# ScalarE waits at the start of each attention round in the loop over the middle heads

A Trainium2 kernel in raw Bass, reviewed for correctness before it was run.

## The reference

~~~python
import numpy as np
import jax
import jax.numpy as jnp
def _softmax(x, axis=-1):
    return jax.nn.softmax(x, axis=axis)
def _gelu(x):
    return jax.nn.gelu(x, approximate=True)
def _silu(x):
    return jax.nn.silu(x)
def _sigmoid(x):
    return jax.nn.sigmoid(x)
def _layernorm(x, axis=-1, eps=1e-5):
    m = jnp.mean(x, axis=axis, keepdims=True)
    v = jnp.var(x, axis=axis, keepdims=True)
    return (x - m) / jnp.sqrt(v + eps)
def _scatter_add(tgt, idx, src, axis=0):
    return tgt.at[idx].add(src)
def _segment_sum(src, seg, n):
    return jax.ops.segment_sum(src, seg, n)
kernel_name = 'mk_adj_preln_d2_adj_512_eabbc8'
def setup_inputs(seed: int = 0):
    np.random.seed(seed)
    _w = jnp.asarray
    def _rec_inputs():
        import jax
        import jax.numpy as jnp
        _gk = jax.random.key(seed)
        x = -0.0005207 + 1.001 * jax.random.normal(jax.random.fold_in(_gk, 1), (3327, 512), jnp.float32)
        _a = jax.random.bernoulli(jax.random.fold_in(_gk, 2), 0.00240457, (3327, 3327))
        adj = _a.astype(jnp.int32)
        return x, adj
    x, adj = _rec_inputs()
    def _L0_gnn_setup():
        import jax, jax.numpy as jnp
        import numpy as np
        ALPHA = 0.2
        NEG_INF = -9000000000000000.0
        N, IN_F, H, OUT_F = (4096, 512, 4, 128)
        key = jax.random.key(seed)
        ks = jax.random.split(key, 6)
        x = jax.random.normal(ks[0], (N, IN_F), dtype=jnp.float32)
        adj = jax.random.randint(ks[1], (N, N), 0, 2, dtype=jnp.int32)
        M = jax.random.uniform(ks[2], (N, N), dtype=jnp.float32)
        W = jax.random.normal(ks[3], (IN_F, H * OUT_F), dtype=jnp.float32) * (1.414 * (2.0 / (IN_F + H * OUT_F)) ** 0.5)
        a_self = jax.random.normal(ks[4], (1, H, OUT_F), dtype=jnp.float32) * 0.1
        a_neighs = jax.random.normal(ks[5], (1, H, OUT_F), dtype=jnp.float32) * 0.1
        return {'x': x, 'adj': adj, 'M': M, 'W': W, 'a_self': a_self, 'a_neighs': a_neighs}
    _L0_gnn_all = _L0_gnn_setup()
    _L0_gnn_in = {k: v for k, v in _L0_gnn_all.items() if k in ('W', 'a_self', 'a_neighs', )}
    del _L0_gnn_all
    def _L1_gnn_setup():
        import jax, jax.numpy as jnp
        import numpy as np
        key = jax.random.key(seed)
        kX, kA, k1, k2, k3, k4 = jax.random.split(key, 6)
        N, Cin, Cout = (8192, 512, 512)
        X = jax.random.normal(kX, (N, Cin), dtype=jnp.float32)
        A = jax.random.randint(kA, (N, N), 0, 2, dtype=jnp.int32)
        bound = 1.0 / np.sqrt(Cin)
        W_nb = jax.random.uniform(k1, (Cout, Cin), jnp.float32, -bound, bound)
        b_nb = jax.random.uniform(k2, (Cout,), jnp.float32, -bound, bound)
        W_line = jax.random.uniform(k3, (Cout, Cin), jnp.float32, -bound, bound)
        b_line = jax.random.uniform(k4, (Cout,), jnp.float32, -bound, bound)
        return {'X': X, 'A': A, 'W_nb': W_nb, 'b_nb': b_nb, 'W_line': W_line, 'b_line': b_line, 'neibor_num': 64}
    _L1_gnn_all = _L1_gnn_setup()
    _L1_gnn_in = {k: v for k, v in _L1_gnn_all.items() if k in ('W_nb', 'b_nb', 'W_line', 'b_line', )}
    del _L1_gnn_all
    return {
        "x": x,
        "adj": adj,
        "L0_gnn_W": _L0_gnn_in["W"],
        "L0_gnn_a_self": _L0_gnn_in["a_self"],
        "L0_gnn_a_neighs": _L0_gnn_in["a_neighs"],
        "L1_gnn_W_nb": _L1_gnn_in["W_nb"],
        "L1_gnn_b_nb": _L1_gnn_in["b_nb"],
        "L1_gnn_W_line": _L1_gnn_in["W_line"],
        "L1_gnn_b_line": _L1_gnn_in["b_line"],
    }
def reference(x, adj, L0_gnn_W, L0_gnn_a_self, L0_gnn_a_neighs, L1_gnn_W_nb, L1_gnn_b_nb, L1_gnn_W_line, L1_gnn_b_line):
    import jax
    import jax.numpy as jnp
    def _L0_gnn_ref(x, adj, M, W, a_self, a_neighs):
        import jax, jax.numpy as jnp
        import numpy as np
        ALPHA = 0.2
        NEG_INF = -9000000000000000.0
        N, IN_F, H, OUT_F = (4096, 512, 4, 128)
        h = (x @ W).reshape(-1, H, OUT_F)
        attn_s = jnp.sum(h * a_self, axis=-1)
        attn_n = jnp.sum(h * a_neighs, axis=-1)
        scores = attn_s.T[:, :, None] + attn_n.T[:, None, :]
        scores = scores * M[None, :, :]
        scores = jnp.where(scores >= 0, scores, ALPHA * scores)
        scores = jnp.where(adj[None, :, :] > 0, scores, NEG_INF)
        attention = jax.nn.softmax(scores, axis=-1)
        h_prime = jnp.einsum('hij,jhf->ihf', attention, h)
        return h_prime.reshape(-1, H * OUT_F)
    def _L1_gnn_ref(X, A, W_nb, b_nb, W_line, b_line, neibor_num):
        import jax, jax.numpy as jnp
        import numpy as np
        Ab = A > 0
        keep = Ab & (jnp.cumsum(Ab.astype(jnp.int32), axis=1) <= neibor_num)
        cnt = keep.sum(axis=1, keepdims=True).astype(X.dtype)
        nb_sum = keep.astype(X.dtype) @ X
        nb_mean = nb_sum / jnp.maximum(cnt, 1.0)
        xj = jax.nn.leaky_relu(nb_mean @ W_nb.T + b_nb)
        xi = jax.nn.leaky_relu(X @ W_line.T + b_line)
        return xi + jnp.where(cnt > 0, xj, jnp.zeros((), X.dtype))
    h = jnp.maximum(_layernorm(x, axis=-1), 0.0)
    x = x + _L0_gnn_ref(h, adj, adj, L0_gnn_W, L0_gnn_a_self, L0_gnn_a_neighs)
    h = jnp.maximum(_layernorm(x, axis=-1), 0.0)
    x = x + _L1_gnn_ref(h, adj, L1_gnn_W_nb, L1_gnn_b_nb, L1_gnn_W_line, L1_gnn_b_line, 64)
    return x
_drawn_inputs = setup_inputs
def setup_inputs(seed=0):
    import zlib
    import numpy as np
    out = dict(_drawn_inputs(seed))
    spreads = {}
    factors = {'L1_gnn_b_nb': 4.181, 'L1_gnn_b_line': 3.827}
    for name, (base, spread) in spreads.items():
        noise = np.random.default_rng([zlib.crc32(name.encode()), seed]).standard_normal(out[name].shape)
        drawn = base * np.exp(spread * noise) if base else spread * noise
        out[name] = jnp.asarray(drawn.astype(out[name].dtype))
    for name, factor in factors.items():
        out[name] = (out[name] * factor).astype(out[name].dtype)
    return out
~~~

## The kernel before

This version passed the check below.

Parts that the change does not touch are left out, as marked.

~~~python
from contextlib import ExitStack
import concourse.bass as bass
from concourse import mybir
F32 = mybir.dt.float32
F16 = mybir.dt.float16
BF16 = mybir.dt.bfloat16
I32 = mybir.dt.int32
U16 = mybir.dt.uint16
U8 = mybir.dt.uint8
ALU = mybir.AluOpType
ACT = mybir.ActivationFunctionType
AX_X = mybir.AxisListType.X
ds = bass.ds
def gnn_two_layers(nc, x, adj, W, a_self, a_neighs, W_nb, b_nb, W_line, b_line, out):
    N, C = x.shape
    P = 128
    Q = -(-N // (2 * P))
    NT = 2 * Q
    NP = NT * P
    LAST = N // 2 - (Q - 1) * P
    KT = C // P
    H, FH = a_self.shape[1], a_self.shape[2]
    FA = FH + 1
    CW = Q * P
    NEIGH = 64
    ALPHA = 0.2
    SLOPE = 0.01
    EPS = 1e-5
    EDGE = 192
    KEEP = 64.0
    XS = 2048.0
    WS = 256.0
    YS = 128.0
    U_TOP = 100.0
    HALVES = 16
    HB = [7, 6]
    HS = [0, HB[0]]
    HC = [(0, HB[0] * 2 * P), (HB[0] * 2 * P, N)]
    UNITS_A = NT
    UNITS = 2 * NT
    assert sum(HB) == Q and H * FH == C == 512 and N % 2 == 1
    ROWS = [(0, LAST // 16 * 16), (LAST // 16 * 16, LAST)]
    NR = len(ROWS)
    r_dram = nc.dram_tensor("r_rows", [H * NT, P], F32, kind="Internal").ap()
    r_flat = r_dram.rearrange("(a t) p -> a (t p)", a=1)
    z_dram = nc.dram_tensor("z_rows", [NP, C], F32, kind="Internal").ap()
    def node_rows(m, i, s, c0, c1, a=0, b=P):
        if isinstance(i, int):
            first = 2 * P * i + s + 2 * a
            return m[first:first + 2 * (b - a) - 1:2, c0:c1]
        rows = m[s:s + 2 * P * (Q - s) - 1:2, c0:c1].rearrange("(q m) c -> q m c", m=P)
        return rows[ds(i, 1)].rearrange("q m c -> (q m) c")
    def nxt(i, s):
        return (i, 1) if s == 0 else (i + 1, 0)
    def prv(i, s):
        return (i, 0) if s == 1 else (i - 1, 1)
    def has_nxt2(i):
        return not (isinstance(i, int) and i == Q - 1)
    with ExitStack() as ctx:
        def sb(name, shape, dt):
            return ctx.enter_context(nc.sbuf_tensor(name, shape, dt))
        def sem(name):
            return ctx.enter_context(nc.semaphore(name))
        adjT = sb("adjT", [P, Q, NP, 2], U8)
        adjT16 = adjT[:, :, :, :].rearrange("p q n b -> p q (n b)").bitcast(U16)
        slots = sb("slots", [P, H + 1, NT, FA], F32)
        flat_slots = slots[:, :, :, :].rearrange("p s t f -> p s (t f)")
        work = sb("work", [P, 6 * CW], F32)
        aux = sb("aux", [P, 6 * C], F32)
        def view(region, at, *shape, dt=F32):
            per = {F32: 1, I32: 1, F16: 2, U8: 4, BF16: 2}[dt]
            n = 1
            for k in shape:
                n *= k
            v = region[:, at:at + -(-n // per)].bitcast(dt)[:, 0:n]
            names = "abcd"[:len(shape)]
            return v.rearrange(f"p ({' '.join(names)}) -> p {' '.join(names)}", **dict(zip(names, shape)))
        adj_i = view(flat_slots[:, 0, :], 0, NP, dt=I32)
        W_raw = view(work, 0, KT, C)
        a_raw = work[0:2 * H, KT * C:KT * C + P]
        wT_a = view(flat_slots[:, H - 1, :], 0, H, C)
        r_T = aux[0:H * NT, NP // 4:NP // 4 + P]
        hsum16 = view(work, 3 * CW, 2, KT, P, dt=F16)
        adj8_a = view(work, 4 * CW - NP // 4, NP, dt=U8)
        W16 = view(work, 4 * CW, 2, KT, C, dt=F16)
        hsum = view(work, 4 * CW + KT * C, C)
        R = view(work, 0, 2, CW)
        q = view(work, 2 * CW, 2, CW)
        Pt = view(work, 4 * CW, 2, CW)
        adj8_b = view(aux, 0, NP, dt=U8)
        w_nb_raw = view(aux, 2 * C, KT, C)
        w_line_raw = [view(aux, 0, KT, C // 2), view(work, 0, KT, C // 2)]
        w_nb16 = view(aux, 2 * C, KT * KT, 2, P, dt=F16)
        w_line16 = [view(aux, 0, KT * KT // 2, 2, P, dt=F16), view(work, 0, KT * KT // 2, 2, P, dt=F16)]
        def w_raw(w, k, o):
            if w == 0:
                return w_nb_raw[:, o, k * P:(k + 1) * P]
            return w_line_raw[k // 2][:, o, k % 2 * P:(k % 2 + 1) * P]
        def w_part(w, part, k):
            if w == 0:
                return w_nb16[:, k:KT * KT:KT, part, :]
            return w_line16[k // 2][:, k % 2:KT * KT // 2:2, part, :]
        c_adj = view(work, 2 * CW, NP, dt=I32)
        c_keep8 = view(work, 2 * CW + NP, NP, dt=U8)
        count = view(flat_slots[:, H, :], 0, NP + 4, dt=U8)
        x_c2 = [view(work, 2 * C, C), view(work, CW, C)]
        bline = view(work, CW + C, C)
        hn_c2 = view(work, 2 * CW, 2, C)
        hT16_c2 = view(work, 2 * CW + 2 * C, 2, 2, C, dt=F16)
        zt, zl, zo = (view(work, 4 * CW + 2 * C * k, 2, C) for k in range(3))
        T_BANK, Y_BANK, Z_BANK = (2, 5), (3, 7), (4, 6)
        xb = view(aux, 0, 2, C)
        hn_a = view(aux, 2 * C, 2, C)
        hT16_a = view(aux, 4 * C, 2, 2, C, dt=F16)
        keep16 = view(work, 0, 2, NT, P, dt=F16)
        zin, dt_, dl, do = (view(work, NP + 2 * C * k, 2, C) for k in range(4))
        bnb = view(work, NP + 8 * C, C)
        y16 = slots[:, :, :, 0:FH].bitcast(F16).rearrange("p s t (a f) -> p s t a f", a=2)
        hmean = sb("hmean", [P, C], F32)
        aT = sb("aT", [P, 2 * H], F32)
        wa16 = sb("wa16", [P, 2, KT, 2 * H], F16)
        ident = sb("ident", [P, P], F32)
        ident_b = sb("ident_b", [P, P], BF16)
        ones = sb("ones", [P, P], F32)
        eps = sb("eps", [P, 1], F32)
        cap = sb("cap", [P, 1], F32)
        stats = sb("stats", [P, 2, 6], F32)
        both = sb("both", [P, 2, 2], F32)
        gap = sb("gap", [P, 2, 2], F32)
        cvar = sb("cvar", [P, 2], F32)
        std = sb("std", [P, 2], F32)
        rstd = sb("rstd", [P, 2], F32)
        nbias = sb("nbias", [P, 2], F32)
        sn = sb("sn", [P, 2 * H, NT], F32)
        cnt2 = sb("cnt2", [P, NT, 2], F32)
        rcnt = sb("rcnt", [P, NT], F32)
        top = sb("top", [P, H + 1], F32)
        topa = sb("topa", [P, H + 1], F32)
        Fj = sb("Fj", [P, H, NT], F32)
        r_i = sb("r_i", [P, H, NT], F32)
        Kj = sb("Kj", [P, H, NT], F32)
        nKj = r_i
        flag = sb("flag", [P, 1], I32)
        empty = sb("empty", [P, NT], F32)
        some = sb("some", [P, NT], F32)
        den = sb("den", [P, Q], F32)
        spare = sb("spare", [P, 1], F32)
        spare_a = sb("spare_a", [P, 1], F32)
        ps = ctx.enter_context(nc.psum_tensor("ps", [P, 8, C], F32))
        psb = ps[:, :, :].bitcast(BF16)
        psw = ps[:, :, :].bitcast(U16)
        TPB = 3
        NB = -(-Q // TPB)
        SHARED = NB - 3
        NRB = -(-CW // C)
        BANKS = [[2, 3, 4, 0, 1], [5, 6, 7, 0, 1]]
        OWN = 3
        def acc(c, m):
            return ps[:, BANKS[c][m // TPB], (m % TPB) * FA:(m % TPB + 1) * FA]
        def tile_of(a, L):
            return a[:, 0:H, ds(L, 1), 0:FH].rearrange("p h a f -> p h (a f)")
        def by_head(v):
            return v.rearrange("p (h f) -> p h f", h=H)
        s_x = [sem(f"x_loaded{s}") for s in range(2)]
        s_adj = [sem(f"adj_half{s}_loaded") for s in range(2)]
        s_w0 = sem("w0_loaded")
        s_av = sem("a_loaded")
        s_const = sem("consts_set")
        s_xpad = sem("x_pad_row_zeroed")
        s_apad = sem("adj_pad_rows_zeroed")
        s_cpad = sem("adj8_b_pad_column_zeroed")
        s_bn = sem("bn_stats_done")
        s_gap = sem("mean_gap_done")
        s_gap2 = sem("mean_gap_squared")
        s_mv = sem("variance_done")
        s_std = sem("std_done")
        s_rstd = sem("rstd_done")
        s_coef = sem("ln_coefs_done")
        s_hn = sem("hn_done")
        s_ones = sem("ones_columns_set")
        s_hs0 = sem("hsum_zeroed")
        s_hsum = sem("hsum_added")
        s_at = sem("a_transposed")
        s_atc = sem("aT_copied")
        s_wt0 = sem("w0_transposed")
        s_wt0c = [sem("w0T_first_heads_copied"), sem("w0T_last_heads_copied")]
        s_wa = sem("wa_product_done")
        s_wh = sem("w_high_done")
        s_wl16 = sem("w_and_wa_parts_done")
        s_cast = sem("adj_half_cast")
        s_xT = sem("x_transposed")
        s_hi = sem("hT_high_done")
        s_lo = sem("hT_low_done")
        s_mm = sem("h_product_done")
        s_hev = sem("h_copied")
        s_g = sem("adj_half_transposed")
        s_gev = sem("adj_half_copied")
        s_top = sem("tops_done")
        s_topa = sem("tops_all_done")
        s_nd1 = sem("u_added")
        s_nd = sem("shifted_scores_done")
        s_exp = sem("exps_done")
        s_nk = sem("minus_k_done")
        s_rb = sem("r_rows_broadcast")
        s_rbc = sem("r_rows_copied")
        s_rt = sem("r_transposed")
        s_rtc = sem("rT_copied")
        s_rout = sem("r_stored")
        s_R = [sem(f"R_loaded{c}") for c in range(2)]
        s_cn = sem("count_steps_done")
        s_ctop = sem("count_top_done")
        s_ctopa = sem("count_top_all_done")
        s_flag = sem("flag_done")
        s_hst = sem("hsum_transposed")
        s_hsh = sem("hsum_high_done")
        s_hsl = sem("hsum_low_done")
        s_hm = sem("hmean_product_done")
        s_hmc = sem("hmean_done")
        s_q = sem("q_ready")
        s_p = sem("p_ready")
        s_pe = sem("p_consumed")
        s_den = sem("den_done")
        s_rden = sem("rden_done")
        s_ev = sem("own_bank_copied")
        s_evs = sem("shared_bank_copied")
        c_adjs = sem("c1_adj_loaded")
        c_pad = sem("c1_pad_zeroed")
        c_zero = sem("c1_zeros_set")
        c_scan = sem("c1_scan_done")
        c_dif = sem("c1_difference_done")
        c_keep = sem("c1_keep_done")
        c_g = sem("c1_half_transposed")
        c_gev = sem("c1_half_copied")
        s_wnb = sem("w_nb_loaded")
        s_wl = [sem(f"w_line_half{k}_loaded") for k in range(2)]
        s_bl = sem("b_line_loaded")
        s_bnb = sem("b_nb_loaded")
        s_wt = sem("w_transposed")
        s_wtc = [sem("wT_high_done"), sem("wT_low_done")]
        s_x2 = [sem(f"x_again_loaded{s}") for s in range(2)]
        s_xo = sem("x_added")
        s_x1 = sem("x1_done")
        s_z = sem("z_product_done")
        s_yz = sem("y_product_done")
        s_yhi = sem("y_high_done")
        s_ylo = sem("y_low_done")
        s_zt = sem("z_biased")
        s_zl = sem("z_leaky")
        s_zo = sem("z_done")
        s_zs = [sem(f"z_stored{s}") for s in range(2)]
        s_k16 = sem("keep16_done")
        s_nb = sem("neighbour_sums_done")
        s_dt = sem("mean_biased")
        s_dl = sem("mean_leaky")
        s_do = sem("out_tile_done")
        s_zin = [sem(f"z_loaded{s}") for s in range(2)]
        s_out = [sem(f"out_stored{s}") for s in range(2)]
        LN_A = NT
        def ln_buffers(base, s):
            if base == 0:
                return hn_a[:, s, :], hT16_a[:, s, :, :], ps[:, s, :]
            return hn_c2[:, s, :], hT16_c2[:, s, :, :], ps[:, T_BANK[s], :]
        LATE = Q - 4
        W_ROWS = [(0, k) for k in range(KT)] + [(1, k) for k in range(KT)]
        def w_row_at(c, t):
            g = t - 2 * LATE + (KT + 2) * c
            return g if 0 <= t - 2 * LATE and g < (KT + 2 if c == 0 else 2 * KT) else None
        def w_bank(g):
            return 5 + g % 3 if g < KT + 2 else 2 + g - (KT + 2)
        STEPS = H * 2 * NT
        def in_pairs(eng, body, stop=Q, peel=1):
            end = stop - peel if stop == Q else stop
            for i in range(peel):
                for s in range(2):
                    body(i, s, i == 0 and s == 0, False)
            with eng.Fori(peel, end) as i:
                for s in range(2):
                    body(i, s, False, False)
            for i in range(end, stop):
                for s in range(2):
                    body(i, s, False, i == Q - 1 and s == 1)
        def early(i):
            return isinstance(i, int) and i == 0
        def is_last(i, s):
            return isinstance(i, int) and i == Q - 1 and s == 1
        def loaded(i, s):
            return HALVES * (Q - 1 + NR) if is_last(i, s) else i * HALVES + HALVES
# ... lines 288 to 388 left out
        def _(pool):
            nc.gpsimd.memset(ident[:, :], 0.0).then_inc(s_const, 1)
            nc.gpsimd.memset(ones[:, :], 1.0).then_inc(s_const, 1)
            nc.gpsimd.memset(eps[:, :], EPS).then_inc(s_const, 1)
            nc.gpsimd.memset(cap[:, :], float(NEIGH)).then_inc(s_const, 1)
            nc.gpsimd.memset(adj8_a[:, N:NP], 0).then_inc(s_const, 1)
# ... lines 395 to 398 left out
            nc.gpsimd.tensor_copy(ident_b[:, :], ident[:, :]).then_inc(s_const, 1)
            nc.gpsimd.memset(hsum, 0.0).then_inc(s_hs0, 1)
            pool.wait_ge(s_hs0, 1)
            pool.wait_ge(s_wa, 1)
            nc.gpsimd.memset(slots[:, 1:H + 1, :, FH:FA], 1.0).then_inc(s_ones, 1)
            def sum_h(i, s, first, last):
                pool.wait_ge(s_hn, i * 2 + s + 1)
                if not first:
                    pool.wait_ge(s_hsum, i * 2 + s)
                nc.gpsimd.tensor_tensor(hsum, hsum, hn_a[:, s, :], ALU.add).then_inc(s_hsum, 1)
            in_pairs(pool, sum_h, stop=Q - 1)
            pool.wait_ge(s_hsum, NT - 2)
            nc.gpsimd.memset(xb[P - 32:P, 1, :], 0.0).then_inc(s_xpad, 1)
            pool.wait_ge(s_xpad, 1)
            sum_h(Q - 1, 0, False, False)
            sum_h(Q - 1, 1, False, True)
            pool.wait_ge(s_hsum, NT)
            nc.gpsimd.memset(adj8_b[:, N:NP], 0).then_inc(s_cpad, 1)
            pool.wait_ge(s_top, 1)
            nc.gpsimd.partition_all_reduce(topa[:, 0:H], top[:, 0:H], P, bass.bass_isa.ReduceOp.max) \
              .then_inc(s_topa, 1)
            pool.wait_ge(s_topa, 1)
            for g, (c0, c1) in enumerate(HC):
                pool.wait_ge(s_cast, UNITS - 3 + g)
                nc.gpsimd.memset(adj_i[P - 32:P, c0:c1], 0).then_inc(s_apad, 1)
                pool.wait_ge(s_apad, g + 1)
            pool.wait_ge(s_ctop, 1)
            nc.gpsimd.partition_all_reduce(topa[:, H:H + 1], top[:, H:H + 1], P, bass.bass_isa.ReduceOp.max) \
              .then_inc(s_ctopa, 1)
            def add_x(i, s):
                pool.wait_ge(s_x2[s], loaded(i, s))
                o = tile_of(slots, i + s * Q)
                nc.gpsimd.tensor_tensor(o, by_head(x_c2[s]), o, ALU.add).then_inc(s_xo, 1)
            pool.wait_ge(s_ev, (2 * H - 1) * OWN)
            pool.wait_ge(s_evs, (2 * H - 1) * SHARED)
            add_x(0, 0)
            pool.wait_ge(s_flag, 1)
            many = pool.value_load(flag[0:1, 0:1], min_val=0, max_val=1)
            with pool.If(many > 0):
                pool.wait_ge(c_scan, NT - 1)
                nc.gpsimd.memset(c_adj[P - 32:P, :], 0).then_inc(c_pad, 1)
                pool.wait_ge(c_gev, UNITS)
            def add_z(i, s):
                pool.wait_ge(s_zl, i * 2 + s + 1)
                if not early(i):
                    pool.wait_ge(s_zs[s], i * HALVES)
                nc.gpsimd.tensor_tensor(by_head(zo[:, s, :]), by_head(zl[:, s, :]), tile_of(slots, i + s * Q),
                                        ALU.add).then_inc(s_zo, 1)
            def stage_c2(i, s, first, last):
                if has_nxt2(i) and not is_last(*nxt(i, s)) and not (isinstance(i, int) and i == Q - 2 and s == 1):
                    add_x(*nxt(i + 1, s))
                if not first:
                    add_z(*prv(i, s))
            pool.wait_ge(s_ev, (2 * H - 1) * OWN + 1)
            add_x(0, 1)
            add_x(1, 0)
            pool.wait_ge(s_ev, 2 * H * OWN)
            pool.wait_ge(s_evs, 2 * H * SHARED)
            in_pairs(pool, stage_c2, peel=2)
            add_z(Q - 1, 1)
        @block.scalar
        def _(act):
            def std_(i, s, base):
                act.wait_ge(s_mv, i * 2 + s + (base + 1))
                nc.scalar.activation(std[:, s:s + 1], cvar[:, s:s + 1], ACT.Sqrt, bias=eps[:, 0:1],
                                     scale=1.0 / C).then_inc(s_std, 1)
            def relu(i, s, base, src, semaphores):
                t = i * 2 + s
                act.wait_ge(s_coef, t + (base + 1))
                if not early(i):
                    for sm, v in semaphores:
                        act.wait_ge(sm, t + (v - 1))
                nc.scalar.activation(by_head(ln_buffers(base, s)[0]), src(i, s), ACT.Relu, bias=nbias[:, s:s + 1],
                                     scale=rstd[:, s:s + 1]).then_inc(s_hn, 1)
            def cast(i, g, b, dst):
                u = i * 2 + g + b * UNITS_A
                c0, c1 = HC[g]
                if is_last(i, b):
                    act.wait_ge(s_adj[g], HALVES * (2 * Q - 1 + NR))
                else:
                    act.wait_ge(s_adj[g], i * HALVES + (b * Q + 1) * HALVES)
                if b or not early(i):
                    act.wait_ge(s_g, u - 1)
                nc.scalar.activation(dst[:, c0:c1], adj_i[:, c0:c1], ACT.Copy, scale=float(EDGE),
                                     accum_out=cnt2[:, ds(i + b * Q, 1), g]).then_inc(s_cast, 1)
            def hT_high(i, s, base):
                t = i * 2 + s
                act.wait_ge(s_xT, t + (base + 1))
                if not early(i):
                    act.wait_ge(s_mm if base == 0 else s_yz, t - 1)
                _, hT16, bank = ln_buffers(base, s)
                nc.scalar.activation(hT16[:, 0, :], bank, ACT.Copy, scale=XS).then_inc(s_hi, 1)
            def x_src(i, s):
                return by_head(xb[:, s, :])
            a_used = [(s_xT, 0), (s_hsum, 0)]
            def stage_a(i, s, first, last):
                hT_high(i, s, 0)
                if not last:
                    relu(*nxt(i, s), 0, x_src, a_used)
                cast(i, s, 0, adj8_a)
                if has_nxt2(i):
                    std_(i + 1, s, 0)
            act.wait_ge(s_const, 7)
            std_(0, 0, 0)
            relu(0, 0, 0, x_src, a_used)
            act.wait_ge(s_w0, HALVES)
            nc.scalar.activation(W16[:, 0, :, :], W_raw, ACT.Copy, scale=WS).then_inc(s_wh, 1)
            for h in range(H // 2, H):
                act.wait_ge(s_wt0, h + 1)
                nc.scalar.activation(wT_a[:, h, :], ps[:, 4 + h, :], ACT.Copy).then_inc(s_wt0c[1], 1)
            std_(0, 1, 0)
            in_pairs(act, stage_a, peel=2)
            act.wait_ge(s_hst, 1)
            nc.scalar.activation(hsum16[:, 0, :, :], ps[:, 0, :].rearrange("p (k n) -> p k n", k=KT), ACT.Copy,
                                 scale=XS / N).then_inc(s_hsh, 1)
            act.wait_ge(s_nd, 2)
            nc.scalar.activation(r_i[:, :, :], r_i[:, :, :], ACT.Exp, scale=1.0 - ALPHA).then_inc(s_exp, 1)
            nc.scalar.activation(Kj[:, :, :], Fj[:, :, :], ACT.Exp, scale=ALPHA).then_inc(s_exp, 1)
            act.wait_ge(s_exp, 2)
            nc.scalar.activation(Fj[:, :, :], Fj[:, :, :], ACT.Exp).then_inc(s_exp, 1)
            act.wait_ge(s_hm, 1)
            nc.scalar.activation(hmean[:, :], ps[:, 2, :], ACT.Copy, scale=1.0 / (XS * WS)).then_inc(s_hmc, 1)
            for b in range(NRB):
                act.wait_ge(s_rb, b + 1)
                n = min(C, CW - b * C)
                nc.scalar.activation(R[:, 0, b * C:b * C + n], ps[:, 4 + b, 0:n], ACT.Copy).then_inc(s_rbc, 1)
            act.wait_ge(s_nk, 1)
            act.wait_ge(s_exp, 3)
            act.wait_ge(s_g, UNITS_A)
            act.wait_ge(s_cpad, 1)
            def q_step(h, c, i, s, first=False):
                L = i + s * Q
                if not first:
                    act.wait_ge(s_p, h * (2 * NT) + i * 2 + (c * NT + s - 1))
                nc.scalar.activation(q[:, s, :], R[:, c, :], ACT.Relu,
                                     bias=nKj[:, ds(h, 1), ds(L, 1)].rearrange("p a b -> p (a b)"),
                                     scale=Fj[:, ds(h, 1), ds(L, 1)].rearrange("p a b -> p (a b)")).then_inc(s_q, 1)
            def shared_banks(h, c):
                act.wait_ge(s_rden, h * 2 + (c + 1))
                nc.scalar.activation(spare_a[:, :], eps[:, :], ACT.Copy)
                for b in range(OWN, NB):
                    for m in range(b * TPB, min(b * TPB + TPB, Q)):
                        ins = nc.scalar.activation(slots[:, ds(h, 1), c * Q + m, 0:FH].rearrange("p a f -> p (a f)"),
                                                   acc(c, m)[:, 0:FH], ACT.Copy, scale=den[:, m:m + 1])
                    ins.then_inc(s_evs, 1)
            def first_steps(h, c, before):
                for s in range(2):
                    q_step(h, c, 0, s)
                shared_banks(*before)
            act.wait_ge(s_rbc, NRB)
            for s in range(2):
                q_step(0, 0, 0, s, first=True)
                if s == 0:
                    act.wait_ge(s_rt, 1)
                    nc.scalar.activation(r_T, ps[0:H * NT, 1, 0:P], ACT.Copy).then_inc(s_rtc, 1)
                cast(0, s, 1, adj8_b)
            with act.Fori(1, Q - 1) as i:
                for s in range(2):
                    q_step(0, 0, i, s)
                    cast(i, s, 1, adj8_b)
            for s in range(2):
                q_step(0, 0, Q - 1, s)
                cast(Q - 1, s, 1, adj8_b)
            act.wait_ge(s_R[1], HALVES)
            first_steps(0, 1, (0, 0))
            with act.Fori(1, Q) as i:
                for s in range(2):
                    q_step(0, 1, i, s)
            with act.Fori(1, H - 1) as h:
                for c in range(2):
                    act.wait_ge(s_R[c], h * HALVES + c * HALVES)
                    first_steps(h, c, (h, 0) if c else (h - 1, 1))
                    with act.Fori(1, Q) as i:
                        for s in range(2):
                            q_step(h, c, i, s)
            for c in range(2):
                act.wait_ge(s_R[c], (H - 1 + c) * HALVES)
                first_steps(H - 1, c, (H - 1, 0) if c else (H - 2, 1))
                with act.Fori(1, LATE) as i:
                    for s in range(2):
                        q_step(H - 1, c, i, s)
                for t in range(2 * LATE, NT):
                    q_step(H - 1, c, t // 2, t % 2)
                    g = w_row_at(c, t - 2)
                    if g is not None:
                        act.wait_ge(s_wt, g + 1)
                        nc.scalar.activation(w_part(W_ROWS[g][0], 0, W_ROWS[g][1]),
                                             ps[:, w_bank(g), :].rearrange("p (o n) -> p o n", o=KT), ACT.Copy,
                                             scale=WS).then_inc(s_wtc[0], 1)
                    if c == 1 and t == NT - 2:
                        std_(0, 0, LN_A)
            act.wait_ge(s_flag, 1)
            many = act.value_load(flag[0:1, 0:1], min_val=0, max_val=1)
            with act.If(many > 0):
                act.wait_ge(c_gev, UNITS)
            def y_high(i, s):
                act.wait_ge(s_yz, i * 2 + s + 1)
                act.wait_ge(s_zo, i * 2 + s + 1)
                act.dma_start(z_dram[ds((i + s * Q) * P, P), :], zo[:, s, :]).then_inc(s_zs[s], HALVES)
                nc.scalar.activation(y16[:, 0:H, ds(i + s * Q, 1), 0, :].rearrange("p h a f -> p h (a f)"),
                                     by_head(ps[:, Y_BANK[s], :]), ACT.Copy, scale=YS / (XS * WS)).then_inc(s_yhi, 1)
            def x1_src(i, s):
                return tile_of(slots, i + s * Q)
            def stage_c2(i, s, first, last):
                if not first:
                    hT_high(i, s, LN_A)
                if not early(i):
                    y_high(i - 1, s)
                if has_nxt2(i):
                    std_(i + 1, s, LN_A)
                if not first and not last:
                    relu(*nxt(i, s), LN_A, x1_src, [(s_xT, LN_A)])
            act.wait_ge(s_p, STEPS)
            relu(0, 0, LN_A, x1_src, [(s_xT, LN_A)])
            hT_high(0, 0, LN_A)
            shared_banks(H - 1, 1)
            std_(0, 1, LN_A)
            relu(0, 1, LN_A, x1_src, [])
            in_pairs(act, stage_c2, peel=2)
            y_high(Q - 1, 0)
            def to16(i, s, first, last):
                if not early(i):
                    act.wait_ge(s_nb, i * 2 + s - 1)
                nc.scalar.activation(keep16[:, s, :, :].rearrange("p (q b) i -> p q i b", b=2),
                                     adjT[:, :, ds((i + s * Q) * P, P), :], ACT.Copy, scale=1.0 / KEEP) \
                  .then_inc(s_k16, 1)
                if first:
                    y_high(Q - 1, 1)
                    act.wait_ge(s_zt, NT)
            act.wait_ge(s_z, NT)
            in_pairs(act, to16)
        @block.vector
        def _(dve):
            def variance(i, s, base, src):
                t = i * 2 + s
                if base == 0:
                    dve.wait_ge(s_x[s], loaded(i, s))
                nc.vector.bn_stats(stats[:, s, :], src(i, s)).then_inc(s_bn, 1)
                dve.wait_ge(s_bn, t + (base + 1))
                if base or not early(i):
                    dve.wait_ge(s_hn, t + (base - 1))
                nc.vector.tensor_tensor(both[:, s, :], stats[:, s, 1:3], stats[:, s, 4:6], ALU.add)
                nc.vector.tensor_tensor(gap[:, s, 0:1], stats[:, s, 1:2], stats[:, s, 4:5], ALU.subtract) \
                  .then_inc(s_gap, 1)
                dve.wait_ge(s_gap, t + (base + 1))
                nc.vector.scalar_tensor_tensor(out=gap[:, s, 1:2], in0=gap[:, s, 0:1], scalar=C / 4,
                                               in1=gap[:, s, 0:1], op0=ALU.mult, op1=ALU.mult).then_inc(s_gap2, 1)
                dve.wait_ge(s_gap2, t + (base + 1))
                nc.vector.tensor_tensor(cvar[:, s:s + 1], both[:, s, 1:2], gap[:, s, 1:2], ALU.add).then_inc(s_mv, 1)
            def coefs(i, s, base):
                t = i * 2 + s
                dve.wait_ge(s_std, t + (base + 1))
                nc.vector.reciprocal(rstd[:, s:s + 1], std[:, s:s + 1]).then_inc(s_rstd, 1)
                dve.wait_ge(s_rstd, t + (base + 1))
                nc.vector.scalar_tensor_tensor(out=nbias[:, s:s + 1], in0=both[:, s, 0:1], scalar=-0.5,
                                               in1=rstd[:, s:s + 1], op0=ALU.mult, op1=ALU.mult).then_inc(s_coef, 1)
            def copy_half(i, g, b, offset, of, to):
                dve.wait_ge(of, i * 2 + (offset + g + 1))
                nc.vector.tensor_copy(adjT16[:, HS[g]:HS[g] + HB[g], ds((i + b * Q) * P, P)],
                                      psw[:, 6 + g, 0:HB[g] * P].rearrange("p (j i) -> p j i", i=P)).then_inc(to, 1)
            def hT_low(i, s, base):
                dve.wait_ge(s_hi, i * 2 + s + (base + 1))
                _, hT16, bank = ln_buffers(base, s)
                nc.vector.scalar_tensor_tensor(out=hT16[:, 1, :], in0=bank, scalar=XS, in1=hT16[:, 0, :],
                                               op0=ALU.mult, op1=ALU.subtract).then_inc(s_lo, 1)
            def copy_h(i, s):
                dve.wait_ge(s_mm, i * 2 + s + 1)
                L = i + s * Q
                nc.vector.tensor_scalar(tile_of(slots[:, 1:H + 1], L), by_head(ps[:, 2 + s, :]), 1.0 / (XS * WS), None,
                                        ALU.mult)
# ... lines 669 to 672 left out
            def stage_a(i, s, first, last):
                if not first and not last:
                    coefs(*nxt(i, s), 0)
                hT_low(i, s, 0)
# ... lines 677 to 742 left out
            def denominators(h, c):
                rnd = h * 2 + c
                FULL = OWN * TPB
# ... lines 746 to 784 left out
            def last_head_round(c):
                for t in range(2 * LATE, NT):
                    p_step(H - 1, c, t // 2, t % 2)
                    g = w_row_at(c, t - 1)
                    if g is not None:
                        w_low(g)
                    if c == 1 and t == NT - 4:
                        x1_variance(0, 0)
            def round_(h, c, before, with_adj=False, until=Q):
# ... lines 794 to 901 left out
            def stage_d(i, s, first, last):
                t = i * 2 + s
                L = i + s * Q
# ... lines 905 to 918 left out
        def _(pe):
# ... lines 920 to 1006 left out
            def step(h, c, i, s):
                fst, lst = early(i) and s == 0, is_last(i, s)
                pe.wait_ge(s_p, h * (2 * NT) + i * 2 + (c * NT + s + 1))
                for m in range(Q):
                    if fst and m == OWN * TPB and not (early(h) and c == 0):
                        pe.wait_ge(s_evs, h * (2 * SHARED) + c * SHARED)
                    ins = nc.tensor.matmul(acc(c, m), Pt[:, s, m * P:(m + 1) * P],
                                           slots[:, ds(h + 1, 1), ds(i + s * Q, 1), :].rearrange("p a b f -> p (a b f)"),
                                           start=(fst and m % TPB == 0), stop=lst, skip_group_check=True)
                ins.then_inc(s_pe, 1)
            def round_(h, c, with_adj=False, with_w=False):
# ... lines 1018 to 1067 left out
            def products(i, s):
# ... lines 1069 to 1072 left out
                for w in (1, 0):
                    if w == 0 and not early(i):
                        pe.wait_ge(s_ylo, t - 1)
                    for k in range(KT):
# ... lines 1077 to 1079 left out
            def stage_c2(i, s, first, last):
                if early(i) and s == 1:
                    products(0, 0)
                    pe.wait_ge(s_ev, 2 * H * OWN)
                    pe.wait_ge(s_evs, 2 * H * SHARED)
                transposes(i, s, LN_A)
                if not first and not (early(i) and s == 1):
                    products(*prv(i, s))
            pe.wait_ge(s_wtc[1], 2 * KT)
            in_pairs(pe, stage_c2, peel=2)
            products(Q - 1, 1)
            def stage_d(i, s, first, last):
# ... lines 1092 to 1094 left out
                for j in range(NT):
                    if first and j in (0, NT - 2):
                        pe.wait_ge(s_ylo, NT - 2 if j == 0 else NT)
                    for part in range(2):
                        ins = nc.tensor.matmul(ps[:, s, :], keep16[:, s, j, :], y16[:, 0:H, j // 2 + j % 2 * Q, part, :],
                                               start=(j == 0 and part == 0), stop=(j == NT - 1 and part == 1))
                ins.then_inc(s_nb, 1)
            in_pairs(pe, stage_d)
_INS = ['x', 'adj', 'L0_gnn_W', 'L0_gnn_a_self', 'L0_gnn_a_neighs', 'L1_gnn_W_nb', 'L1_gnn_b_nb', 'L1_gnn_W_line',
        'L1_gnn_b_line']
def kernel(**inputs):
# ... lines 1106 to 1111 left out
    for name in _INS:
        a = _np.ascontiguousarray(inputs[name])
        arrays[f"in_{name}_dram"] = a
        args.append(nc.dram_tensor(f"in_{name}_dram", a.shape, _mybir.dt.from_np(a.dtype), kind="ExternalInput").ap())
    args.append(nc.dram_tensor("out_0_dram", inputs['x'].shape, _mybir.dt.float32, kind="ExternalOutput").ap())
# ... lines 1117 to 1120 left out
~~~

## The change

At the start of each round inside the register-held head loop, the ScalarE stream waits on `s_p` and then issues an activation whose bias and scale addresses come from registers. The change puts a one-column dummy activation directly behind that wait, as `shared_banks` already does for `s_rden`. The dummy carries the wait in the engine queue, so the sequencer can go on preparing the addresses of the real activation. The scratch tensor `spare_a` grows to three columns, so each kind of carrier has its own.

~~~diff
--- before.py
+++ after.py
@@ -144,9 +144,9 @@
         empty = sb("empty", [P, NT], F32)
         some = sb("some", [P, NT], F32)
         den = sb("den", [P, Q], F32)
         spare = sb("spare", [P, 1], F32)
-        spare_a = sb("spare_a", [P, 1], F32)
+        spare_a = sb("spare_a", [P, 3], F32)
         ps = ctx.enter_context(nc.psum_tensor("ps", [P, 8, C], F32))
         psb = ps[:, :, :].bitcast(BF16)
         psw = ps[:, :, :].bitcast(U16)
         TPB = 3
@@ -525,18 +525,22 @@
             act.wait_ge(s_nk, 1)
             act.wait_ge(s_exp, 3)
             act.wait_ge(s_g, UNITS_A)
             act.wait_ge(s_cpad, 1)
+            def carry_wait(k):
+                nc.scalar.activation(spare_a[:, k:k + 1], eps[:, :], ACT.Copy)
             def q_step(h, c, i, s, first=False):
                 L = i + s * Q
                 if not first:
                     act.wait_ge(s_p, h * (2 * NT) + i * 2 + (c * NT + s - 1))
+                    if not isinstance(h, int) and isinstance(i, int):
+                        carry_wait(s)
                 nc.scalar.activation(q[:, s, :], R[:, c, :], ACT.Relu,
                                      bias=nKj[:, ds(h, 1), ds(L, 1)].rearrange("p a b -> p (a b)"),
                                      scale=Fj[:, ds(h, 1), ds(L, 1)].rearrange("p a b -> p (a b)")).then_inc(s_q, 1)
             def shared_banks(h, c):
                 act.wait_ge(s_rden, h * 2 + (c + 1))
-                nc.scalar.activation(spare_a[:, :], eps[:, :], ACT.Copy)
+                carry_wait(2)
                 for b in range(OWN, NB):
                     for m in range(b * TPB, min(b * TPB + TPB, Q)):
                         ins = nc.scalar.activation(slots[:, ds(h, 1), c * Q + m, 0:FH].rearrange("p a f -> p (a f)"),
                                                    acc(c, m)[:, 0:FH], ACT.Copy, scale=den[:, m:m + 1])
~~~

## The check

The check is the build for the chip, then a run in the instruction-level simulator with its race detector on. The run must end, and the outputs must be finite and agree with the reference within bounds. The ways it can end:

A. it passes
B. a data race: two accesses to the same memory (SBUF, PSUM or DRAM) that nothing orders, a PSUM bank conflict among them
C. a semaphore race: a wait that different increments can meet, or an increment or clear that is not ordered with a wait and can change what the wait sees
D. deadlock or hang: instructions wait on each other for ever, whether the build finds the cycle, the simulator stops, or the run times out
E. NaN or inf turns up in an output or on the way
F. wrong values: finite, but they differ from the reference by more than the check allows
G. a read of memory that was never written or still holds another tile's data, or an access out of bounds
H. the build refuses the kernel: no space, an operand or instruction that the hardware rules do not allow, or a check of the builder such as low-precision accumulation
I. the chip stops the program with an error

## The review, before the run

Sizes: N = 3327, so Q = 13, NT = 26, CW = 1664, H = 4. STEPS is 208.

**Where the new instruction runs.** The guard is `not isinstance(h, int) and isinstance(i, int)`. A register `h` occurs only under `act.Fori(1, H - 1)`, that is h = 1 and 2. An integer `i` there occurs only in `first_steps`, with i = 0. This gives 2 heads × 2 rounds × 2 parities = 8 extra dummies. The peeled heads 0 and H-1, and the inner `Fori(1, Q)` loops, are unchanged. `k` is the Python integer `s`, so the column index is static.

**Ordering of q.** `q[:, s, :]` is written by ScalarE and read by VectorE. The wait is still `h * (2 * NT) + i * 2 + (c * NT + s - 1)`. For h = 1, c = 0 it asks for 51 and then 52. Step 52 reuses the buffer of step 50, and step 53 that of step 51, so each count covers the right consumer. The real activation now starts behind a dummy that holds the wait. The Trainium skill's PSUM page says ScalarE's queue is strict FIFO, so the activation cannot pass the dummy. `shared_banks` already relies on this: its reads of `acc` and `den` follow a dummy placed after the `s_rden` wait.

**R.** `act.wait_ge(s_R[c], ...)` still precedes `first_steps` in program order. Its count and the reload path are not touched.

**Write after write on spare_a.** This deserves the least trust, because the dummies have no `then_inc`.
- Within one round, columns 0 and 1, and likewise columns 1 and 2, are written with no completion wait between them. They are disjoint bytes.
- Column 0 is rewritten one round later, 26 steps on. For h = 1 the c = 1 dummy waits for `s_p` >= 77. VectorE's steps up to 76 depend on `s_q` increments made by ScalarE instructions issued after the c = 0 dummy, so the earlier write is complete.
- Column 1 follows the same argument with 78.
- The step from c = 1 of h = 1 to c = 0 of h = 2 waits for 103 and 104, which again lies behind newer `s_q` increments.
- Column 2 keeps the old pattern: one write per round behind `s_rden`, which the previous version passed with on the whole tensor.

**Reads.** Nothing reads `spare_a`, so stale or unwritten bytes there do not matter. `eps` is written once by GpSimd and covered by `act.wait_ge(s_const, 7)` at the top of the ScalarE stream.

**Semaphore counts.** No increment is added or removed. `s_q` still gets one increment per q step and `s_evs` still gets SHARED = 2 per round. `s_rden` waits keep their values.

**Deadlock.** The dummy waits only for what the q step already waited for. Steps up to T-2 or T-1 depend on q activations already issued ahead of it in the FIFO. The following `shared_banks` keeps its place after both q steps.

**Space.** Summing the declarations gives about 212,144 bytes per partition before and 212,152 after. The SBUF page's usable size of about 208 KiB is 212,992. With 32-byte padding per tensor the total is about 212,576 either way, because 4 and 12 bytes pad alike. `spare_a` is also the last SBUF allocation shown, so nothing shown moves.

**Operands.** `spare_a[:, k:k + 1]` is a [128, 1] fp32 slice at a 4-byte-aligned address. The instruction form is the one already in `shared_banks`. Copy is a filler function in every table set according to the ScalarE page, so no wrong table can be hit.

**Numerics.** All arithmetic that feeds the output is the same.

The remaining doubt is whether the race detector accepts a register-valued wait carried by one ScalarE instruction for the next. The same loop already does this with `s_rden`.

Chances: A 94%, B 2.5%, C 0.5%, D 1%, E 0.2%, F 0.5%, G 0.3%, H 0.8%, I 0.2%.

Forecast: A.

## The result

The version passed the check.

## An earlier try

An earlier version of this change failed with a data race:

~~~text
RaceCondition: Single-core race (core 0)
WRITE(spare_a) without proper synchronization with prior op WRITE(spare_a) which is Activation instruction #201, but this WRITE is only synchronized with Activation instructions through #200.
Prior Instruction I-858 : ACT Activation wait:S[p_ready]>=R[Activation_tmp_855] out=[dt.float32@spare_a_set:[[1, 128], [1, 1]]] in=[dt.float32@eps_set:[[1, 128], [1, 1]], 0, 1, 0] func=ActivationFunctionType.Copy 
Current Instruction I-869 : ACT Activation wait:S[p_ready]>=R[Activation_tmp_853] out=[dt.float32@spare_a_set:[[1, 128], [1, 1]]] in=[dt.float32@eps_set:[[1, 128], [1, 1]], 0, 1, 0] func=ActivationFunctionType.Copy 
~~~

From that version to this one:

~~~diff
--- before.py
+++ after.py
@@ -139,19 +139,19 @@
         Fj = sb("Fj", [P, H, NT], F32)
         r_i = sb("r_i", [P, H, NT], F32)
         Kj = sb("Kj", [P, H, NT], F32)
         nKj = r_i
         flag = sb("flag", [P, 1], I32)
         empty = sb("empty", [P, NT], F32)
         some = sb("some", [P, NT], F32)
         den = sb("den", [P, Q], F32)
         spare = sb("spare", [P, 1], F32)
-        spare_a = sb("spare_a", [P, 1], F32)
+        spare_a = sb("spare_a", [P, 3], F32)
         ps = ctx.enter_context(nc.psum_tensor("ps", [P, 8, C], F32))
         psb = ps[:, :, :].bitcast(BF16)
         psw = ps[:, :, :].bitcast(U16)
         TPB = 3
         NB = -(-Q // TPB)
         SHARED = NB - 3
         NRB = -(-CW // C)
         BANKS = [[2, 3, 4, 0, 1], [5, 6, 7, 0, 1]]
         OWN = 3
@@ -520,32 +520,32 @@
             nc.scalar.activation(hmean[:, :], ps[:, 2, :], ACT.Copy, scale=1.0 / (XS * WS)).then_inc(s_hmc, 1)
             for b in range(NRB):
                 act.wait_ge(s_rb, b + 1)
                 n = min(C, CW - b * C)
                 nc.scalar.activation(R[:, 0, b * C:b * C + n], ps[:, 4 + b, 0:n], ACT.Copy).then_inc(s_rbc, 1)
             act.wait_ge(s_nk, 1)
             act.wait_ge(s_exp, 3)
             act.wait_ge(s_g, UNITS_A)
             act.wait_ge(s_cpad, 1)
-            def carry_wait():
-                nc.scalar.activation(spare_a[:, :], eps[:, :], ACT.Copy)
+            def carry_wait(k):
+                nc.scalar.activation(spare_a[:, k:k + 1], eps[:, :], ACT.Copy)
             def q_step(h, c, i, s, first=False):
                 L = i + s * Q
                 if not first:
                     act.wait_ge(s_p, h * (2 * NT) + i * 2 + (c * NT + s - 1))
                     if not isinstance(h, int) and isinstance(i, int):
-                        carry_wait()
+                        carry_wait(s)
                 nc.scalar.activation(q[:, s, :], R[:, c, :], ACT.Relu,
                                      bias=nKj[:, ds(h, 1), ds(L, 1)].rearrange("p a b -> p (a b)"),
                                      scale=Fj[:, ds(h, 1), ds(L, 1)].rearrange("p a b -> p (a b)")).then_inc(s_q, 1)
             def shared_banks(h, c):
                 act.wait_ge(s_rden, h * 2 + (c + 1))
-                carry_wait()
+                carry_wait(2)
                 for b in range(OWN, NB):
                     for m in range(b * TPB, min(b * TPB + TPB, Q)):
                         ins = nc.scalar.activation(slots[:, ds(h, 1), c * Q + m, 0:FH].rearrange("p a f -> p (a f)"),
                                                    acc(c, m)[:, 0:FH], ACT.Copy, scale=den[:, m:m + 1])
                     ins.then_inc(s_evs, 1)
             def first_steps(h, c, before):
                 for s in range(2):
                     q_step(h, c, 0, s)
                 shared_banks(*before)
~~~

## Which parts matter

Each of these was run through the same check:

- the change without its part at lines 533 to 533 (from `nc.scalar.activation(q[:, s, :], R[:, c, :], ACT.Relu,`) of the kernel before: passed the check
- the change without its part at lines 538 to 538 (from `nc.scalar.activation(spare_a[:, :], eps[:, :], ACT.Copy)`) of the kernel before: was refused by the build ("AssertionError: activation free size mismatch: AP[0] has 3 elements per partition, AP[1] has 1 elements per partition /   line 459, in gnn_two_layers: @block.scalar /   line 567, in _: first_steps(0, 1, (0, 0))")

## Why

**spare_a, the riskiest place.** The new dummies carry no `then_inc`, so a dummy's completion is known only through a later ScalarE instruction that does increment something. Between the two dummies of one `first_steps` lies a q activation that increments `s_q`, but the second dummy's wait does not reach that increment. What keeps them apart is the address: `carry_wait(s)` writes column 0 or 1, and `shared_banks` calls `carry_wait(2)`.

The earlier try decides this. It had one column, and the detector reported a write "only synchronized with Activation instructions through #200", with the prior write at #201. The printed ScalarE stream can be counted up to that point:
- 6 instructions before `in_pairs(act, stage_a, peel=2)`.
- 101 in stage A: 26 `hT_high`, 25 `relu`, 26 `cast`, 24 `std_`.
- 9 for `hsum16`, the three exps, `hmean` and four R copies.
- 53 in round (0, 0): 26 q steps, 26 casts, one `r_T` copy.
- 31 in round (0, 1): 26 q steps, one dummy, four shared-bank copies.

That makes 200. So #201 is the dummy for `h` = 1, `c` = 0, `s` = 0, and #203 is the dummy for `s` = 1. The second waits for 1·52 + 0 + (0 + 1 − 1) = 52. Step 52 consumes the 52nd q activation, which is #200. The wait therefore proves completion through #200 and stops one instruction short of the first dummy.

**The same column one round later.** Column 0 is rewritten at `c` = 1 behind a wait for 77, and column 1 behind 78. Steps up to those counts need q activations issued after the earlier dummy. At `h` = 2 the waits are 103 and 104 for `c` = 0, and 129 and 130 for `c` = 1. This relies on VectorE's step waiting for `s_q`, which is inferred from the names because `p_step` is left out. The pass agrees with it.

**Column 2.** It is still written once per round behind `act.wait_ge(s_rden, h * 2 + (c + 1))`, as in the version before, which passed. Whether it could share column 1 with the `s` = 1 dummy is not shown: that depends on whether VectorE reaches `denominators` before or after its first steps of the new round, and that code is left out; not run.

**q.** The value in `act.wait_ge(s_p, ...)` is unchanged. The dummy now takes that wait, and the q activation follows it on the same engine. The detector accepted this. The run without the inserted guard and dummy also passed, so the dummies are not needed for correctness.

**Shape.** Widening `spare_a` and slicing it belong together. With the old `spare_a[:, :]` left in `shared_banks`, the build refused: "AP[0] has 3 elements per partition, AP[1] has 1 elements per partition".

**Counts.** The dummies increment nothing, so the counts of `s_q` and `s_evs` are as before. A `then_inc(s_q, 1)` on them would shift every later count; not run.

**Not settled.** No timing is shown, so whether the dummies save sequencer time is open. The earlier report names one race, so it does not show whether the pair formed by the `s` = 1 dummy and the `shared_banks` dummy would also have been reported.

## On a chip

No run on a chip is shown. The Trainium skill's VectorE page reports measured same-engine hazards without a semaphore, so engine order alone should not be trusted there. In the printed code nothing reads `spare_a`; a chip question that remains is whether a register-valued wait on the dummy holds back the q activation behind it, which rests on the strict FIFO stated for ScalarE's queue and on no run.

## The review in hindsight

The forecast of A was right. The deciding step was the paragraph on write after write, which began from the fact that "the dummies have no `then_inc`". It then separated two cases: inside a round, columns 0 and 1, and likewise columns 1 and 2, "are written with no completion wait between them", so it relied on their being disjoint bytes; across rounds, the waits 77, 78, 103 and 104 lie behind newer `s_q` increments. That is the distinction on which the earlier one-column try failed.

The review did not lean on in-order issue to excuse two writes to one place. It used the FIFO for the q activation behind its wait and in the deadlock paragraph; across rounds it took a later `s_q` increment, which VectorE had waited for, as proof that an earlier dummy was complete.

Its remaining doubt, whether the detector accepts a register-valued wait carried by one instruction for the next, was closed by the run. Its claim about `s_q` dependence rests on `p_step`, which is left out, and is an inference rather than a reading. There is no real flaw to name.

## What to carry to other kernels

An added instruction that nobody reads still writes somewhere, and the simulator's race detector reported two writes of one engine to the same bytes as a race although both were issued in order on that engine. Where such an instruction increments no semaphore, count which earlier instruction the next writer's wait really proves complete; here it fell one instruction short. For ScalarE's writes to SBUF, as here, giving each close-by writer its own bytes removes the need for an order between those writes, but the next write to the same bytes, here a round later, still needs one; check also that every use of the widened scratch tensor is sliced to match.
